# A change to a kernel

A Trainium2 kernel in Tile. Each change is traced through the code before it is run; then its result is given, and at the end why.

## The inputs

From the reference program:

~~~python
kernel_name = 'mk_adaln_d2_jaxref_r4_15f364'
~~~

The reference program's inputs, by name, type and shape:

~~~text
L0_attn_x: float32 [2, 1024, 512]
L0_attn_Wk: float32 [64, 512]
L0_attn_Wv: float32 [64, 512]
L0_attn_Wq: float32 [64, 512]
L0_attn_Wa_w: float32 [64, 512]
L0_attn_Wa_b: float32 [64]
L0_attn_lam: float32 [64]
L0_attn_norm_w: float32 [64]
L0_attn_Wo: float32 [512, 64]
L0_ffn_w_gate_up: float32 [4096, 512]
L0_ffn_w_proj: float32 [512, 2048]
L0_c: float32 [2, 512]
L0_wmod: float32 [512, 3072]
L1_attn_time_decay: float32 [512]
L1_attn_time_first: float32 [512]
L1_attn_time_mix_key: float32 [1, 1, 512]
L1_attn_time_mix_value: float32 [1, 1, 512]
L1_attn_time_mix_receptance: float32 [1, 1, 512]
L1_attn_Wk: float32 [512, 512]
L1_attn_Wv: float32 [512, 512]
L1_attn_Wr: float32 [512, 512]
L1_attn_Wo: float32 [512, 512]
L1_ffn_wq_gate: int32 [1408, 512]
L1_ffn_s_gate: float32 [1408]
L1_ffn_wq_up: int32 [1408, 512]
L1_ffn_s_up: float32 [1408]
L1_ffn_wq_down: int32 [512, 1408]
L1_ffn_s_down: float32 [512]
L1_c: float32 [2, 512]
L1_wmod: float32 [512, 3072]
~~~

## The kernel

This version passes the check below. Parts that the changes do not touch are left out, as marked.

~~~python
from contextlib import ExitStack
import concourse.bass as bass
import concourse.tile as tile
from concourse import mybir
from concourse.masks import make_identity
from concourse._compat import with_exitstack
F32 = mybir.dt.float32
BF16 = mybir.dt.bfloat16
F32R = mybir.dt.float32r
I32 = mybir.dt.int32
AF = mybir.ActivationFunctionType
ALU = mybir.AluOpType
PSUM = bass.MemoryType.PSUM
P = 128
B, S, D = 2, 1024, 512
ND = D // P
TT = 64
NC = S // TT
GT = 2
NG = NC // GT
TG = GT * TT
NTOK = GT * P
GF = 4
NTF = GF * P
LAG = 2
DS = 64
LEVELS = (1, 2, 4, 8, 16, 32)
# ... lines 28 to 31 left out
DH = D // 2
MC = 64
LN_EPS = 1e-5
F32_EPS = 1.1920928955078125e-07
@with_exitstack
def block_pair_kernel(ctx: ExitStack, tc: tile.TileContext, a: dict, out: bass.AP):
    nc = tc.nc
    def pool(stack, name, bufs=1, **kw):
        return stack.enter_context(tc.tile_pool(name=name, bufs=bufs, **kw))
    const = pool(ctx, "const")
    xpool = pool(ctx, "xpool")
    small = pool(ctx, "small", bufs=3)
# ... lines 44 to 46 left out
    def ct(shape, name, dt=F32, p=None):
        return (p or const).tile(shape, dt, tag=name, name=name)
    ident = ct([P, P], "ident")
# ... lines 50 to 54 left out
    bcols = bones[:, 0:P:TT]
# ... lines 56 to 69 left out
    mhalf = ct([P, 1], "mhalf")
# ... lines 71 to 76 left out
    x = [xs[:, c] for c in range(NC)]
    def load_x(c0, c1):
        for b in range(B):
            nc.sync.dma_start(
                xs[b * TT:(b + 1) * TT, c0:c1, :],
                a["x"][b, c0 * TT:c1 * TT, :].rearrange("(c t) n -> t c n", t=TT),
            )
    def small_vec(src, name, cols):
        t = ct([P, cols], name)
        nc.sync.dma_start(t, src.rearrange("(c p) -> p c", p=P))
        return t
    def twice(src, name):
        t = ct([P, 1], name)
        for b in range(B):
            nc.sync.dma_start(t[b * DS:(b + 1) * DS, :], src.unsqueeze(1))
        return t
    def cond(layer):
        cT = ct([P, ND, B], f"cT{layer}")
        nc.sync.dma_start(cT, a[f"c{layer}"].rearrange("(k p) b -> p k b", p=P))
        sc = ct([P, ND, B], f"sc{layer}")
        nc.scalar.activation(sc, cT, AF.Sigmoid)
        scp = ct([P, ND, MC], f"scp{layer}")
        nc.vector.memset(scp, 0.0)
        nc.vector.tensor_mul(scp[:, :, 0:B], sc, cT)
        return scp
    def load_wmod(wmp, layer, i, eng):
        halves = []
        for s in range(2):
            wm = wmp.tile([P, ND, DH], F32, tag="wm", name=f"wm{layer}_{i}_{s}", bufs=3)
            c0 = i * D + s * DH
            eng.dma_start(
                wm, a[f"wmod{layer}"][:, c0:c0 + DH].rearrange("(k p) n -> p k n", p=P)
            )
            halves.append(wm)
        return halves
    def mod_rows(wm, psp, tag, scp, name, tmp):
        ps = psp.tile([P, D], F32, tag=tag, name=f"ps_{name}")
        for s in range(2):
            for k in range(ND):
                r = k % 2 * MC
                nc.tensor.matmul(
                    ps[r:r + MC, s * DH:(s + 1) * DH], scp[:, k, :], wm[s][:, k, :],
                    start=(k < 2), stop=(k >= 2),
                )
        rows = tmp.tile([P, D], F32, tag="mrow", name=f"mrow_{name}")
        nc.scalar.copy(rows, ps)
        return rows
    def mod_cols(rows, psp, tag, name, plus_one):
        ps = psp.tile([P, ND, B], F32, tag=tag, name=f"pc_{name}")
        for d in range(ND):
            nc.tensor.matmul(
                ps[:, d, :], rows[:, d * P:(d + 1) * P], pick[:, 0:P:TT], start=True, stop=True
            )
        t = ct([P, ND * B], name)
        nc.vector.tensor_scalar_add(t, ps.rearrange("p d b -> p (d b)"), 1.0 if plus_one else 0.0)
        return t
    def mod_gate(rows, psp, tag, name, p):
        ps = psp.tile([P, D], F32, tag=tag, name=f"pg_{name}")
        nc.tensor.matmul(ps, pick, rows, start=True, stop=True)
        g = ct([P, D], name, p=p)
        mag = work.tile([P, D], F32, tag="mag", name=f"mag_{name}")
        nc.scalar.activation(mag, ps, AF.Abs)
        nc.vector.tensor_scalar_max(mag, mag, 0.25)
        nc.vector.tensor_scalar(g, ps, 0.0, 2.0, ALU.is_ge, ALU.mult)
        nc.vector.scalar_tensor_tensor(g, g, 1.0, mag, ALU.subtract, ALU.mult)
        return g
    def norm_tokens(g, tile_of, name):
        mv = small.tile([P, GF, 2], F32, tag="mvf", name=f"mv_{name}")
        for j in range(GF):
            st = small.tile([P, 6], F32, tag="st", name=f"st_{name}_{j}")
            nc.vector.bn_stats(st, x[GF * g + j])
            nc.vector.bn_aggr(mv[:, j, :], st)
        rstd = rsqrt(mv[:, :, 1], 1.0, "ln", GF, name)
# ... lines 150 to 181 left out
    def residual(c, po, rs, gate, name):
        t = work.tile([P, D], F32, tag="res", name=f"res_{name}_{c}")
        if rs is None:
            nc.vector.tensor_tensor(t, po, gate, ALU.mult)
        else:
            nc.vector.scalar_tensor_tensor(t, po, rs, gate, ALU.mult, ALU.mult)
        nc.gpsimd.tensor_tensor(x[c], x[c], t, ALU.subtract if name == "w" else ALU.add)
    def rsqrt(src, count, key, n, name):
        r = small.tile([P, n], F32, tag=f"irms_{key}", name=f"rs_{name}")
        nc.vector.tensor_scalar(r, src, 1.0 / count, eps[key], ALU.mult, ALU.add)
        nc.gpsimd.tensor_tensor(r, r, mhalf.to_broadcast([P, n]), ALU.pow)
        return r
    mods = {}
    with ExitStack() as la:
        wgu = [
            wts.tile([P, ND, 2, 4 * P], F32R, tag=f"wa{s}", name=f"wgu{s}") for s in range(4)
# ... lines 198 to 201 left out
        w0a = pool(sp, "w0a")
# ... lines 203 to 218 left out
        mdiag = ct([P, TT], "mdiag", I32, p=w0a)
        nc.vector.tensor_tensor(mdiag, cols, lane.to_broadcast([P, TT]), ALU.is_equal)
        ps_p = pool(sp, "ps_p", bufs=2, space=PSUM)
        ps_g = pool(sp, "ps_g", bufs=1, space=PSUM)
# ... lines 223 to 226 left out
        proj = work = pool(sp, "proj", bufs=1)
        pair = pool(sp, "pair", bufs=1)
        scan = pool(sp, "scan", bufs=2)
        step = pool(sp, "step", bufs=2)
        gms = [ct([P, GT * 3, TT], f"gm{z}", p=w0a) for z in range(2)]
        for gm in gms:
            nc.gpsimd.memset(gm, 0.0)
        eye = ct([P, TT], "eye", p=w0a)
        nc.vector.tensor_tensor(eye, ident[:, 0:TT], ident[:, TT:P], ALU.add)
        def both(to, weights, moving, start=True, stop=True, **kw):
            for b in range(B):
                rows = slice(b * DS, (b + 1) * DS)
                nc.tensor.matmul(
                    to[rows], weights[rows], moving[rows], start=start, stop=stop, **kw
                )
        def project(g):
            mv = small.tile([P, GT, 2], F32, tag="mv", name=f"mv_a_{g}")
            for j in range(GT):
                st = small.tile([P, 6], F32, tag="st", name=f"st_a_{g}_{j}")
                nc.vector.bn_stats(st, x[GT * g + j])
                nc.vector.bn_aggr(mv[:, j, :], st)
            rstd = rsqrt(mv[:, :, 1], 1.0, "ln", GT, f"a_{g}")
            off = small.tile([P, GT], F32, tag="off", name=f"off_a_{g}")
            nc.vector.scalar_tensor_tensor(off, mv[:, :, 0], -1.0, rstd, ALU.mult, ALU.mult)
            xns = []
            for j in range(GT):
                xn = work.tile([P, D], F32, tag="xn", name=f"xn_a_{g}_{j}", bufs=2)
                nc.scalar.activation(
                    xn, x[GT * g + j], AF.Identity, scale=rstd[:, j:j + 1], bias=off[:, j:j + 1]
                )
                xns.append(xn)
            hT = proj.tile([P, ND, GT, B, TT], F32, tag="hT", name=f"hTa_{g}")
            for d0 in range(0, ND, 2):
                pt = ps_p.tile([P, 2, GT, B, TT], F32, tag="pp", name=f"pt_a_{g}_{d0}")
                for e in range(2):
                    d = d0 + e
                    for j in range(GT):
                        nc.tensor.transpose(
                            pt[:, e, j].rearrange("p b t -> p (b t)"),
                            xns[j][:, d * P:(d + 1) * P], ident,
                        )
                    for b in range(B):
                        k = d * B + b
                        nc.scalar.activation(
                            hT[:, d, :, b], pt[:, e, :, b], AF.Identity,
                            scale=mods["ca0"][:, k:k + 1], bias=mods["sa0"][:, k:k + 1],
                        )
            pk = ps_p.tile([P, 3, TG], F32, tag="pp", name=f"pk_{g}")
            for i in range(3):
                for d in range(ND):
                    for b in range(B):
                        nc.tensor.matmul(
                            pk[b * DS:(b + 1) * DS, i, :].rearrange("p (j t) -> p j t", j=GT),
                            wkqa[:, d, i, :], hT[:, d, :, b],
                            start=(d == 0), stop=(d == ND - 1),
                        )
            sq = proj.tile([P, 2, TG], F32, tag="kqsq", name=f"kqsq_{g}")
            nc.scalar.activation(sq, pk[:, 0:2, :], AF.Square)
            al = proj.tile([P, TG], F32, tag="al", name=f"al_{g}", bufs=2)
            nc.scalar.activation(al, pk[:, 2, :], AF.Tanh, scale=0.5, bias=wab)
            nc.scalar.activation(al, al, AF.Exp, scale=clog, bias=clog)
            pv = ps_p.tile([P, GT, DS], F32, tag="pp", name=f"pv_{g}")
            for j in range(GT):
                for d in range(ND):
                    nc.tensor.matmul(
                        pv[:, j, :], hT[:, d, j].rearrange("p b t -> p (b t)"), wkqa[:, d, 3, :],
                        start=(d == 0), stop=(d == ND - 1),
                    )
            v = scan.tile([P, GT, DS], F32, tag="v", name=f"v_{g}", bufs=3)
            nc.scalar.copy(v, pv)
            pn = ps_p.tile([P, 2, B], F32, tag="pp", name=f"pn_{g}")
            for i in range(2):
                nc.tensor.matmul(pn[:, i, :], sq[:, i, :], bcols, start=True, stop=True)
            rt = small.tile([P, 2 * B], F32, tag="rt", name=f"rt_{g}")
            nc.vector.tensor_scalar_max(rt, pn.rearrange("p i b -> p (i b)"), 1e-24)
            nc.gpsimd.tensor_tensor(rt, rt, mhalf.to_broadcast([P, 2 * B]), ALU.pow)
            rb = proj.tile([P, 2 * B, DS], F32, tag="rb", name=f"rb_{g}")
            nc.scalar.copy(rb, rt.unsqueeze(2).to_broadcast([P, 2 * B, DS]))
            pr = ps_p.tile([P, 2, TG], F32, tag="pp", name=f"pr_{g}")
            for i in range(2):
                nc.tensor.matmul(
                    pr[:, i, :], rb[:, i * B:(i + 1) * B, :].rearrange("p b d -> p (b d)"), ident,
                    start=True, stop=True,
                )
            rn = proj.tile([P, 2, TG], F32, tag="rn", name=f"rn_{g}")
            nc.scalar.copy(rn, pr)
            kqr = proj.tile([P, 3, TG], F32, tag="kqr", name=f"kqr_{g}", bufs=3)
            nc.vector.tensor_tensor(kqr[:, 0:2], pk[:, 0:2], rn, ALU.mult)
            nc.vector.tensor_tensor(kqr[:, 2], kqr[:, 1], al, ALU.mult)
            return kqr, al, v
        def pairs(g, kqr, al, v):
            gm = gms[g % 2]
            kqv = kqr.rearrange("p i (j t) -> p i j t", j=GT)
            gmv = gm.rearrange("p (j i) t -> p j i t", j=GT)
            kl = pair.tile([P, GT, TT], F32, tag="kl", name=f"kl_{g}", bufs=2)
            klf = kl.rearrange("p j t -> p (j t)")
            nc.vector.scalar_tensor_tensor(
                klf, al, 1.0, kqr[:, 0], ALU.subtract, ALU.mult
            )
            pd = ps_g.tile([P, GT, TT], F32, tag="pg", name=f"pd_{g}")
            for j in range(GT):
                both(pd[:, j], kl[:, j], kqv[:, 1, j])
            nc.vector.copy_predicated(
                gmv[:, :, 2, :], mdiag.unsqueeze(1).to_broadcast([P, GT, TT]), pd
            )
            tot = al
            for h in LEVELS:
                nb = TT // (2 * h)
                ps = ps_g.tile([P, GT, 3, TT // 2], F32, tag="pg", name=f"pg_{g}_{h}")
                right = kqr.rearrange("p i (n two h) -> p i n two h", two=2, h=h)[:, :, :, 1, :]
                for j in range(GT):
                    both(
# ... lines 339 to 341 left out
                nc.vector.copy_predicated(
                    gm.rearrange("p i (n two h) -> p i n two h", two=2, h=h)[:, :, :, 1, :],
                    masks[h].rearrange("p (n h) -> p n h", h=h).unsqueeze(1).to_broadcast(
                        [P, GT * 3, nb, h]
# ... lines 346 to 350 left out
                nc.vector.tensor_tensor(
                    left, left, tv[:, :, 1].unsqueeze(2).to_broadcast([P, GT * nb, h]), ALU.mult
                )
                nc.vector.tensor_tensor(
                    right, right,
                    tv[:, :, 0].unsqueeze(1).unsqueeze(3).to_broadcast([P, 3, GT * nb, h]),
                    ALU.mult,
                )
                nxt = pair.tile([P, GT * nb], F32, tag=f"tot{h}", name=f"tot_{g}_{h}")
                nc.vector.tensor_tensor(nxt, tv[:, :, 0], tv[:, :, 1], ALU.mult)
                tot = nxt
            atot = scan.tile([P, GT], F32, tag="atot", name=f"atot_{g}")
            nc.vector.tensor_copy(atot, tot)
            pe = ps_g.tile([P, GT, 2, TT], F32, tag="pg", name=f"pe_{g}")
            for j in range(GT):
                both(pe[:, j, 0], kl[:, j], eye)
                both(pe[:, j, 1], gmv[:, j, 0], eye)
            kem = scan.tile([P, GT, 2, TT], F32, tag="kem", name=f"kem_{g}")
            nc.scalar.copy(kem, pe)
            im = pair.tile([P, GT, TT], F32, tag="im", name=f"im_{g}")
            nc.gpsimd.tensor_tensor(
                im, gmv[:, :, 0], eye.unsqueeze(1).to_broadcast([P, GT, TT]), ALU.add
            )
            pm2 = ps_g.tile([P, GT, TT], F32, tag="pg", name=f"pm2_{g}")
            for j in range(GT):
                both(pm2[:, j], gmv[:, j, 0], kem[:, j, 1])
            m2 = pair.tile([P, GT, TT], F32, tag="m2", name=f"m2_{g}")
            nc.scalar.copy(m2, pm2)
            pse = ps_g.tile([P, GT, TT], F32, tag="pg", name=f"pse_{g}")
            for j in range(GT):
                both(pse[:, j], m2[:, j], im[:, j])
            inv = scan.tile([P, GT, TT], F32, tag="inv", name=f"inv_{g}")
            nc.vector.tensor_tensor(inv, pse, im, ALU.add)
            return gmv, kqv, kem, inv, atot, v
        state = [None]
        def surprise(pe, name):
            t = "_t" if name[-1] == "t" else ""
            sq = step.tile([P, DS], F32, tag=f"sq{t}", name=f"sq_{name}")
            err = step.tile([P, 1], F32, tag=f"err{t}", name=f"err_{name}")
            th = step.tile([P, 1], F32, tag=f"th{t}", name=f"th_{name}")
            nc.scalar.activation(sq, pe, AF.Square, accum_out=err)
            nc.scalar.activation(th, err, AF.Tanh, scale=0.5 / (1.0 + 1e-6))
            return th
        def twice_residual(pu, th, w, name):
            z = "_t" if name[-1] == "t" else ""
            t = step.tile([P, DS], F32, tag=f"rt{z}", name=f"rt_{name}")
            nc.vector.scalar_tensor_tensor(t, w, -2.0, pu, ALU.mult, ALU.add)
            r = step.tile([P, DS], F32, tag=f"r{z}", name=f"r_{name}")
            nc.vector.scalar_tensor_tensor(r, pu, th, t, ALU.mult, ALU.add)
            return r
        def chunk_in(j, ops, name):
            gbv, kqd, kem, inv, atot, v = ops
            h = state[0]
            be = ps_u.tile([P, 2, DS], F32, tag="u", name=f"u_{name}")
            nc.tensor.matmul(
                be, ident, v[:, j].unsqueeze(1).to_broadcast([P, 2, DS]), start=True, stop=True
            )
            for i in range(2):
                both(be[:, i], kqd[:, i, j], h, start=False, skip_group_check=True)
            return be[:, 0], be[:, 1]
        def chunk_out(j, ops, w, yT, ysq, name):
            gbv, kqd, kem, inv, atot, v = ops
            h = state[0]
            ph = ps_c.tile([P, DS], F32, tag="c", name=f"ph_{name}")
            both(ph, kem[:, j, 0], w)
            hn = step.tile([P, DS], F32, tag="h", name=f"h_{name}")
            nc.vector.scalar_tensor_tensor(hn, h, atot[:, j:j + 1], ph, ALU.mult, ALU.add)
            state[0] = hn
            py = ps_o.tile([P, TT], F32, tag="o", name=f"py_{name}")
            both(py, h, kqd[:, 2, j], stop=False)
            both(py, w, gbv[:, j, 2], start=False)
            nc.scalar.copy(yT[:, j, :], py)
            nc.scalar.activation(ysq[:, j, :], py, AF.Square)
        miss = ct([P, NC], "miss", p=w0a)
        size = ct([P, NC], "size", p=w0a)
        def delta_chunk(c, j, ops, yT, ysq):
            gbv, kqd, kem, inv, atot, v = ops
            pu, pe = chunk_in(j, ops, f"{c}")
            b0 = step.tile([P, DS], F32, tag="b0", name=f"b0_{c}")
            nc.vector.tensor_copy(b0, pu)
            pw = ps_c.tile([P, DS], F32, tag="c", name=f"pw_{c}")
            both(pw, inv[:, j], b0)
            wa = step.tile([P, DS], F32, tag="wa", name=f"wa_{c}")
            nc.vector.tensor_copy(wa, pw)
            for o, i in ((pe, 1), (pu, 0)):
                both(o, gbv[:, j, i], wa, start=False, skip_group_check=True)
            r = twice_residual(pu, surprise(pe, f"{c}"), wa, f"{c}")
            pd = ps_c.tile([P, DS], F32, tag="c", name=f"pd_{c}")
            both(pd, inv[:, j], r)
            w = step.tile([P, DS], F32, tag="w", name=f"w_{c}")
            nc.vector.scalar_tensor_tensor(w, pd, 0.5, wa, ALU.mult, ALU.add)
            dw = step.tile([P, DS], F32, tag="dw", name=f"dw_{c}")
            nc.scalar.mul(dw, pd, 0.5)
            chunk_out(j, ops, w, yT, ysq, f"{c}")
            for o, i in ((pe, 1), (pu, 0)):
                both(o, gbv[:, j, i], dw, start=False, skip_group_check=True)
            r = twice_residual(pu, surprise(pe, f"{c}_t"), w, f"{c}_t")
            for t, to in ((r, miss), (w, size)):
                sq = step.tile([P, DS], F32, tag="sq_t", name=f"sq_{c}_{to.name}")
                nc.scalar.activation(sq, t, AF.Square, accum_out=to[:, c:c + 1])
        def general_chunk(c, j, ops, yT, ysq, gp):
            gbv, kqd, kem, inv, atot, v = ops
            pu, pe = chunk_in(j, ops, f"{c}_g")
            be0 = gp.tile([P, 2, DS], F32, tag="b0", name=f"b0_{c}_g")
            w = gp.tile([P, DS], F32, tag="w", name=f"w_{c}_g")
# ... lines 456 to 458 left out
            with tc.For_i(0, TT):
                be = ps_u.tile([P, 2, DS], F32, tag="u", name=f"u_{c}_s")
# ... lines 461 to 465 left out
                pd = ps_c.tile([P, DS], F32, tag="c", name=f"pd_{c}_s")
# ... lines 467 to 469 left out
        def attention_out(g, yT, ysq, name):
            pss = ps_o.tile([P, GT], F32, tag="o", name=f"pssy_{name}")
            for j in range(GT):
                both(pss[:, j:j + 1], ysq[:, j], ones)
            r = rsqrt(pss, DS, "rms_y", GT, f"y_{name}")
            for j in range(GT):
                po = ps_o.tile([P, D], F32, tag="o", name=f"poa_{name}_{j}")
                both(po, yT[:, j], wo)
                residual(GT * g + j, po, r[:, j:j + 1], mods["ga0"], "a")
        def scan_all(chunk, p, name):
            h = p.tile([P, DS], F32, tag="h", name=f"h_init{name}")
            nc.vector.memset(h, 0.0)
            state[0] = h
            ops = pairs(0, *project(0))
            modulation(1)
            ahead = project(1)
            for g in range(NG):
                yT = scan.tile([P, GT, TT], F32, tag="yT", name=f"yT_{g}{name}")
                ysq = scan.tile([P, GT, TT], F32, tag="ysq", name=f"ysq_{g}{name}")
                for j in range(GT):
                    chunk(GT * g + j, j, ops, yT, ysq)
                if g + 1 < NG:
                    ops = pairs(g + 1, *ahead)
                attention_out(g, yT, ysq, f"{g}{name}")
                if g + 2 < NG:
                    ahead = project(g + 2)
                modulation(2)
                quantize(ND)
# ... lines 498 to 503 left out
        wab = twice(a["wa_b"], "wab")
        nc.vector.tensor_scalar_mul(wab, wab, 0.5)
        clog = twice(a["lam"], "clog")
        nc.scalar.activation(clog, clog, AF.Exp, scale=-1.0)
# ... lines 508 to 518 left out
        def ternary(dst, src, psp, tag, name):
            def qt(tag):
                return qp.tile([P, 512], BF16, tag=tag, name=f"{tag}_{name}")
            st = qp.tile([P, 512], F32, tag="qst", name=f"qst_{name}")
# ... lines 523 to 527 left out
            pm = psp.tile([P, 512], F32, tag=tag, name=f"pm_{name}")
# ... lines 529 to 540 left out
        later += [(1, n) for n in ("sa1", "ca1", "ga1", "sb1", "cb1", "gb1")]
        def modulation(n):
            for layer, key in later[:n]:
                if key == "sa1":
                    mods["sc1"] = cond(1)
                i = ("sa", "ca", "ga", "sb", "cb", "gb").index(key[:2])
                sc = mods["sc1"] if layer else sc0
                rows = mod_rows(load_wmod(wmp, layer, i, nc.sync), ps_q, "q", sc, key, w0a)
                if key[0] == "g":
                    to = w0a if key == "ga0" else const if layer else w0
                    mods[key] = mod_gate(rows, ps_q, "q", key, to)
                else:
                    mods[key] = mod_cols(rows, ps_q, "q", key, key[0] == "c")
            del later[:n]
        blocks = [(d, s) for s in range(8) for d in range(ND)]
        def quantize(n):
            for d, s in blocks[:n]:
                ternary(
                    wgu[s % 4][:, d, s // 4, :],
                    a["wgu"][d * P:(d + 1) * P, s * 512:(s + 1) * 512], ps_q, "q", f"gu{d}_{s}",
                )
            del blocks[:n]
# ... lines 563 to 567 left out
        pf = ps_q.tile([1, 1], F32, tag="q", name="pf")
# ... lines 569 to 584 left out
        wp = [wpp.tile([P, 4, D], F32R, tag=f"wp{s}", name=f"wp{s}") for s in range(4)]
# ... lines 586 to 588 left out
        def ffn_norm(g):
            return norm_tokens(g, lambda j: ffn.tile(
                [P, D], F32, tag="xnf", name=f"xn_f_{g}_{j}", bufs=GF
            ), f"f_{g}")
        def ffn_parts(g, xns):
            hh = ffn.tile([P, ND, NTF], F32R, tag="hh", name=f"hh_{g}", bufs=1)
            hl = ffn.tile([P, ND, NTF], F32R, tag="hl", name=f"hl_{g}", bufs=1)
            modulated(
                xns, lambda shape, n: misc.tile(shape, F32, tag="gu", name=n),
                lambda shape, n: ffn.tile(shape, F32, tag="ht", name=n), "0", (hh, hl), f"f_{g}",
            )
            return hh, hl
        def ternary_ffn(g, parts, between):
            acc = ffn.tile([P, NTF], F32, tag="acc", name=f"acc_{g}", bufs=1)
            pos = [
                ps_o.tile([P, D], F32, tag=f"po{j}", name=f"pof_{g}_{j}") for j in range(GF)
            ]
            def project_out(i, *hs):
                for z, part in enumerate(hs):
                    for j in range(GF):
                        nc.tensor.matmul(
                            pos[j], part[:, j * P:(j + 1) * P], wp[i // 4][:, i % 4, :],
                            start=(i == 0 and z == 0), stop=(i == NH0 - 1 and z == 1),
                        )
            hs = []
            for i in range(NH0):
                gu = []
                for s in range(2):
                    o = misc.tile([P, NTF], F32, tag="gu", name=f"gu_{g}_{i}_{s}")
# ... lines 618 to 627 left out
                sg = ffn.tile([P, NTF], F32, tag="sg", name=f"sg_{g}_{i}")
# ... lines 629 to 632 left out
                h1 = ffn.tile([P, NTF], F32R, tag="h0h", name=f"h0h_{g}_{i}", bufs=LAG + 1)
                nc.scalar.copy(h1, h)
                h2 = ffn.tile([P, NTF], F32R, tag="h0l", name=f"h0l_{g}_{i}", bufs=LAG + 1)
# ... lines 636 to 638 left out
                else:
                    hq = ffn.tile([P, NTF], F32, tag="hq", name=f"hq_{g}_{i}", bufs=1)
# ... lines 641 to 652 left out
            pss = misc.tile([P, GF], F32, tag="gu", name=f"pssf_{g}")
# ... lines 654 to 661 left out
        HS = 4
        NS = -(-NH1 // HS)
# ... lines 664 to 670 left out
        def set_width(s):
            return min(HS, NH1 - s * HS)
        def gate_up(s, dt=F32R, name=""):
            return wts.tile([P, ND, 2, HS * P], dt, tag=f"wa{s}", name=f"wi{s}{name}")
        def down(s, dt=F32R, name=""):
            n = set_width(s)
            if s == NS - 1:
                return ffn.tile([P, n, D], dt, tag="wd", name=f"wdi{s}{name}", bufs=1)
            return wpp.tile([P, n, D], dt, tag=f"wp{s * 3}", name=f"wdi{s}{name}")
        def to_float(t, src, stage, col, junk, name):
            n = t.shape[-1]
            st = stage()[:, 0:n]
            nc.sync.dma_start(st, src)
            nc.scalar.activation(t, st, AF.Identity, bias=zp)
            if junk is not None:
                nc.scalar.activation(
                    junk[:, 0:n], t.bitcast(F32), AF.Square, accum_out=isize[:, col:col + 1]
                )
        def convert_gate_up(s, t, stage, junk=None):
            n = set_width(s) * P
            for d in range(ND):
                for z, key in enumerate(("wq_gate", "wq_up")):
                    to_float(
                        t[:, d, z, 0:n], a[key][d * P:(d + 1) * P, s * HS * P:s * HS * P + n],
                        stage, (s * ND + d) * 2 + z, junk, f"g{s}_{d}_{z}",
                    )
        def convert_down(i, wdi, stage, junk=None):
            to_float(
                wdi[i // HS][:, i % HS], a["wq_down"][i * P:(i + 1) * P, :], stage,
                NS * ND * 2 + i, junk, f"d{i}",
            )
        def int_parts(g, xns, split, name, pt_of, ht_of):
            if split and g % 2:
                hp = wts.tile([P, 2, ND, NTF], F32R, tag="wa3", name=f"hp_{g}{name}")
                hps = [hp[:, z] for z in range(2)]
            else:
                hps = [
                    wpp.tile(
                        [P, ND, NTF], F32R if split else F32, tag=f"wp{1 + z}", name=f"hp_{g}_{z}{name}"
                    ) for z in range(1 + split)
                ]
            modulated(xns, pt_of, ht_of, "1", hps, f"i_{g}{name}")
            return hps
        wkvr = []
        def load_w1(s):
            key = ("wk1", "wv1", "wr1", "wo1")[s]
            t = wpp.tile([P, ND, D], F32, tag=f"wp{s}", name=f"w1_{key}")
            nc.sync.dma_start(t, a[key].rearrange("(k p) n -> p k n", p=P))
            wkvr.append(t)
        HB = 2 * B
# ... lines 721 to 726 left out
        table, pts = [], []
        def exp(to, src, func=AF.Exp, scale=-1.0):
            with tc.issue_after(table[0].ins):
                nc.scalar.activation(to, src, func, scale=scale)
        def keys_values():
            kvt = wts.tile([P, 4 * HS * P * 2], F32, tag="wa3", name="kvt")
            nk, nv = HB * (TG + 1), HB * TG
            for z in range(2):
                o = z * (nk + 2 * nv)
                keys.append(kvt[:, o:o + nk].rearrange("p (r t) -> p r t", r=HB))
                vals.append(kvt[:, o + nk:o + nk + nv].rearrange("p (r t) -> p r t", r=HB))
                recs.append(
                    kvt[:, o + nk + nv:o + nk + 2 * nv].rearrange("p (r t) -> p r t", r=HB)
                )
                nc.gpsimd.memset(keys[z][:, :, 0:1], -1e38)
            stage.append(kvt[:, 2 * (nk + 2 * nv):2 * (nk + 2 * nv) + HS * P].bitcast(I32))
        def tokens(g):
            mv = small.tile([P, GT, 2], F32, tag="mv", name=f"mv_w_{g}")
            for j in range(GT):
                st = small.tile([P, 6], F32, tag="st", name=f"st_w_{g}_{j}")
# ... lines 747 to 749 left out
            off = small.tile([P, GT], F32, tag="off", name=f"off_w_{g}")
            nc.vector.scalar_tensor_tensor(off, mv[:, :, 0], -1.0, rstd, ALU.mult, ALU.mult)
            xns = []
            for j in range(GT):
                xn = qp.tile([P, D], F32, tag="qst", name=f"xn_w_{g}_{j}")
# ... lines 755 to 758 left out
            if g == 0:
                n = ND * B * (TG + 1)
                h0 = wts.tile([P, 4 * HS * P * 2], F32, tag="wa2", name="hT_w_0")
                hT = h0[:, 0:n].rearrange("p (r t) -> p r t", r=ND * B)
                diff = h0[:, n:n + ND * B * TG].rearrange("p (r t) -> p r t", r=ND * B)
            else:
                hT = at.tile([P, ND * B, TG + 1], F32, tag="hT", name=f"hT_w_{g}", bufs=2)
                diff = at.tile([P, ND * B, TG], F32, tag="diff", name=f"diff_{g}")
# ... lines 767 to 770 left out
            for d0 in range(0, ND, 2):
                pt = (pts[0] if pts else misc).tile(
# ... lines 773 to 791 left out
        def front(g, hT, diff):
            for i in range(3):
                xm = []
                for d, tag in enumerate(("q_ab", "q_sg", "q_sc", "q_m")):
                    t = qp.tile([P, B, TG], F32, tag=tag, name=f"xm_{g}_{i}_{d}")
# ... lines 797 to 802 left out
                for z in range(2):
                    ps = misc.tile([P, HB, TG], F32, tag="gu", name=f"pkvr_{g}_{i}_{z}")
# ... lines 805 to 825 left out
        def front_early():
            keys_values()
            return tokens(0)
# ... lines 829 to 854 left out
    with ExitStack() as lr:
# ... lines 856 to 861 left out
        exp(pos, pos, scale=1.0)
# ... lines 863 to 876 left out
        def flat(t):
            return t.rearrange("p r t -> p (r t)")
        def recurrence(g, z, rw):
            k, v, ez = keys[z], vals[z], recs[z]
            name = f"{g}_{z}"
            m = at.tile([P, HB, TG + 1], F32, tag="m", name=f"m_{name}", bufs=2)
# ... lines 883 to 886 left out
            dd = at.tile([P, HB, TG], F32, tag="dd", name=f"dd_{name}", bufs=2)
# ... lines 888 to 890 left out
            sv = at.tile([P, 2, HB, TG + 1], F32, tag="sv", name=f"sv_{name}")
            ee = at.tile([P, 2, HB, TG], F32, tag="ee", name=f"ee_{name}")
# ... lines 893 to 909 left out
            nd = at.tile([P, 2, HB, TG + 1], F32, tag="nd", name=f"nd_{name}", bufs=2)
# ... lines 911 to 931 left out
        def rwkv_out(g, rw):
            for j in range(GT):
                po = pw.tile([P, D], F32, tag="pw", name=f"pow_{g}_{j}")
                for c in range(ND):
                    for b in range(B):
                        nc.tensor.matmul(
                            po[b * TT:(b + 1) * TT], rw[:, c, b, j * TT:(j + 1) * TT],
                            wo1[:, c, :], start=(c == 0), stop=(c == ND - 1),
                        )
                residual(GT * g + j, po, None, mods["ga1"], "w")
# ... lines 942 to 948 left out
        sdn = w0.tile([P, D], F32, tag="gb0", name="sdn")
# ... lines 950 to 952 left out
        for g in range(NG):
            rw = at.tile([P, ND, B, TG], F32, tag="rw", name=f"rw_{g}")
# ... lines 955 to 961 left out
            if g < NS:
                junk = at.tile([P, HS * P], F32, tag="junk", name=f"junk_{g}")
                wgi.append(gate_up(g))
                convert_gate_up(g, wgi[g], lambda: stage[0], junk)
        xn2 = [
            at.tile([P, 2, D], F32, tag="hT", name=f"xn_i_{j}", bufs=2) for j in range(2)
        ]
        parts = int_parts(
            0, norm_tokens(0, lambda j: xn2[j // 2][:, j % 2], "i_0"), True, "",
            lambda shape, n: misc.tile(shape, F32, tag="gu", name=n),
            lambda shape, n: qp.tile(shape, F32, tag="qst", name=n),
        )
        wdi = [down(0)]
        for i in range(HS):
            junk = at.tile([P, HS * P], F32, tag="junk", name=f"junk_d{i}")
            convert_down(
                i, wdi, (lambda: stage[0]) if i % 2 else
                (lambda: w0.tile([P, D], I32, tag="gb0", name="ist_d")), junk
# ... lines 980 to 983 left out
    def int_stage():
        return ffn.tile([P, D], I32, tag="ist", name="ist", bufs=3)
    def gu_tile(shape, n):
        return misc.tile(shape, F32, tag="gu", name=n)
    def ht_tile(shape, n):
        return ffn.tile(shape, F32, tag="ht", name=n)
    def int_norm(g, name):
        return norm_tokens(g, lambda j: ffn.tile(
            [P, D], F32, tag="xnf", name=f"xn_i_{g}_{j}{name}", bufs=GF
        ), f"i_{g}{name}")
    def int_out(g, pos, name):
        for j in range(GF):
            c = GF * g + j
            o = ffn.tile([P, D], F32, tag="oi", name=f"oi_{c}{name}", bufs=GF)
# ... lines 998 to 1006 left out
    def int_ffn(g, parts, wgi, wdi, between, name):
        pos = [
            ps_o.tile([P, D], F32, tag=f"po{j}", name=f"poi_{g}_{j}{name}") for j in range(GF)
        ]
        last_part = len(parts) - 1
        def project_out(i, *hs):
            for z, part in enumerate(hs):
                for j in range(GF):
                    nc.tensor.matmul(
                        pos[j], part[:, j * P:(j + 1) * P], wdi[i // HS][:, i % HS, :],
                        start=(i == 0 and z == 0), stop=(i == NH1 - 1 and z == last_part),
                    )
        def project_last(i, *hs):
            for j in range(GF):
                for z, part in enumerate(hs):
                    nc.tensor.matmul(
                        pos[j], part[:, j * P:(j + 1) * P], wdi[i // HS][:, i % HS, :],
                        start=False, stop=(z == last_part),
                    )
        hs = []
        for i in range(NH1):
            gu = []
            for s in range(2):
                o = misc.tile([P, NTF], F32, tag="gu", name=f"gui_{g}_{i}_{s}{name}")
# ... lines 1031 to 1037 left out
            th = ffn.tile([P, NTF], F32, tag="th", name=f"th_{g}_{i}{name}", bufs=LAG + 2)
# ... lines 1039 to 1042 left out
            if last_part:
                h1 = ffn.tile([P, NTF], F32R, tag="h0h", name=f"h1h_{g}_{i}", bufs=LAG + 1)
                nc.scalar.copy(h1, h)
                h2 = ffn.tile([P, NTF], F32R, tag="h0l", name=f"h1l_{g}_{i}", bufs=LAG + 1)
# ... lines 1047 to 1057 left out
    NF = NC // GF
    wdi += [down(s) for s in range(1, NS)]
    for g in range(NF):
        later = []
        def between(i):
            if g == 0 and i + HS < NH1:
                junk = ffn.tile([P, D], F32, tag="ist", name=f"junk_e{i}", bufs=3)
                convert_down(i + HS, wdi, int_stage, junk)
            if g + 1 < NF:
                if i == NH1 - 5:
                    later.append(int_norm(g + 1, ""))
                if i == NH1 - 3:
                    later.append(int_parts(
                        g + 1, later.pop(), True, "", gu_tile, ht_tile
                    ))
# ... lines 1073 to 1077 left out
    pf = misc.tile([1, 1], F32, tag="gu", name="pfi")
# ... lines 1079 to 1097 left out
_SRC = {
# ... lines 1099 to 1115 left out
def kernel(**inputs):
# ... lines 1117 to 1121 left out
    for short, (name, transposed) in _SRC.items():
# ... lines 1123 to 1129 left out
        args[short] = nc.dram_tensor(
            f"in_{short}", v.shape, mybir.dt.from_np(v.dtype), kind="ExternalInput"
        ).ap()
    out = nc.dram_tensor("out_0", (B, S, D), F32, kind="ExternalOutput").ap()
# ... lines 1134 to 1138 left out
~~~

## The check

Each version is built for the chip and then run in the instruction-level simulator with its race detector on. The run must end, and the outputs must be finite and agree with the reference within bounds. A version can fail by a data race, a semaphore race, a deadlock, NaN or inf, wrong values, a read of memory that it has not written, or a refusal by the build. The simulator fills memory that was never written with NaN and refuses most reads of bytes that still belong to an earlier tile. Tile gives a tile its slot at its first write; tiles of one tag take their slots in the order in which the code first writes them, while other ready work may be reordered; a deadlock over slots is found when the kernel is built.

## Change 1, to the kernel above

~~~diff
--- before.py
+++ after.py
@@ -17,7 +17,8 @@
 TT = 64
 NC = S // TT
 GT = 2
-NG = NC // GT
+GROUPS = ((0, 2), (2, 2), (4, 4), (8, 4), (12, 4))
+GM = max(n for _, n in GROUPS)
 TG = GT * TT
 NTOK = GT * P
 GF = 4
@@ -228,7 +229,7 @@
         pair = pool(sp, "pair", bufs=1)
         scan = pool(sp, "scan", bufs=2)
         step = pool(sp, "step", bufs=2)
-        gms = [ct([P, GT * 3, TT], f"gm{z}", p=w0a) for z in range(2)]
+        gms = [ct([P, GM * 3, TT], f"gm{z}", p=w0a) for z in range(2)]
         for gm in gms:
             nc.gpsimd.memset(gm, 0.0)
         eye = ct([P, TT], "eye", p=w0a)
@@ -240,27 +241,29 @@
                     to[rows], weights[rows], moving[rows], start=start, stop=stop, **kw
                 )
         def project(g):
-            mv = small.tile([P, GT, 2], F32, tag="mv", name=f"mv_a_{g}")
-            for j in range(GT):
+            c0, n = GROUPS[g]
+            mv = small.tile([P, n, 2], F32, tag="mv", name=f"mv_a_{g}")
+            for j in range(n):
                 st = small.tile([P, 6], F32, tag="st", name=f"st_a_{g}_{j}")
-                nc.vector.bn_stats(st, x[GT * g + j])
+                nc.vector.bn_stats(st, x[c0 + j])
                 nc.vector.bn_aggr(mv[:, j, :], st)
-            rstd = rsqrt(mv[:, :, 1], 1.0, "ln", GT, f"a_{g}")
-            off = small.tile([P, GT], F32, tag="off", name=f"off_a_{g}")
+            rstd = rsqrt(mv[:, :, 1], 1.0, "ln", n, f"a_{g}")
+            off = small.tile([P, n], F32, tag="off", name=f"off_a_{g}")
             nc.vector.scalar_tensor_tensor(off, mv[:, :, 0], -1.0, rstd, ALU.mult, ALU.mult)
             xns = []
-            for j in range(GT):
+            for j in range(n):
                 xn = work.tile([P, D], F32, tag="xn", name=f"xn_a_{g}_{j}", bufs=2)
                 nc.scalar.activation(
-                    xn, x[GT * g + j], AF.Identity, scale=rstd[:, j:j + 1], bias=off[:, j:j + 1]
+                    xn, x[c0 + j], AF.Identity, scale=rstd[:, j:j + 1], bias=off[:, j:j + 1]
                 )
                 xns.append(xn)
-            hT = proj.tile([P, ND, GT, B, TT], F32, tag="hT", name=f"hTa_{g}")
-            for d0 in range(0, ND, 2):
-                pt = ps_p.tile([P, 2, GT, B, TT], F32, tag="pp", name=f"pt_a_{g}_{d0}")
-                for e in range(2):
+            hT = proj.tile([P, ND, n, B, TT], F32, tag="hT", name=f"hTa_{g}")
+            de = 4 // n
+            for d0 in range(0, ND, de):
+                pt = ps_p.tile([P, de, n, B, TT], F32, tag="pp", name=f"pt_a_{g}_{d0}")
+                for e in range(de):
                     d = d0 + e
-                    for j in range(GT):
+                    for j in range(n):
                         nc.tensor.transpose(
                             pt[:, e, j].rearrange("p b t -> p (b t)"),
                             xns[j][:, d * P:(d + 1) * P], ident,
@@ -271,28 +274,30 @@
                             hT[:, d, :, b], pt[:, e, :, b], AF.Identity,
                             scale=mods["ca0"][:, k:k + 1], bias=mods["sa0"][:, k:k + 1],
                         )
-            pk = ps_p.tile([P, 3, TG], F32, tag="pp", name=f"pk_{g}")
+            pk = ps_p.tile([P, 2, n * TT], F32, tag="pp", name=f"pk_{g}")
+            pa = ps_p.tile([P, n * TT], F32, tag="pp", name=f"pa_{g}")
             for i in range(3):
+                to = pk[:, i, :] if i < 2 else pa
                 for d in range(ND):
                     for b in range(B):
                         nc.tensor.matmul(
-                            pk[b * DS:(b + 1) * DS, i, :].rearrange("p (j t) -> p j t", j=GT),
+                            to[b * DS:(b + 1) * DS, :].rearrange("p (j t) -> p j t", j=n),
                             wkqa[:, d, i, :], hT[:, d, :, b],
                             start=(d == 0), stop=(d == ND - 1),
                         )
-            sq = proj.tile([P, 2, TG], F32, tag="kqsq", name=f"kqsq_{g}")
-            nc.scalar.activation(sq, pk[:, 0:2, :], AF.Square)
-            al = proj.tile([P, TG], F32, tag="al", name=f"al_{g}", bufs=2)
-            nc.scalar.activation(al, pk[:, 2, :], AF.Tanh, scale=0.5, bias=wab)
+            sq = proj.tile([P, 2, n * TT], F32, tag="kqsq", name=f"kqsq_{g}")
+            nc.scalar.activation(sq, pk, AF.Square)
+            al = proj.tile([P, n * TT], F32, tag="al", name=f"al_{g}", bufs=2)
+            nc.scalar.activation(al, pa, AF.Tanh, scale=0.5, bias=wab)
             nc.scalar.activation(al, al, AF.Exp, scale=clog, bias=clog)
-            pv = ps_p.tile([P, GT, DS], F32, tag="pp", name=f"pv_{g}")
-            for j in range(GT):
+            pv = ps_p.tile([P, n, DS], F32, tag="pp", name=f"pv_{g}")
+            for j in range(n):
                 for d in range(ND):
                     nc.tensor.matmul(
                         pv[:, j, :], hT[:, d, j].rearrange("p b t -> p (b t)"), wkqa[:, d, 3, :],
                         start=(d == 0), stop=(d == ND - 1),
                     )
-            v = scan.tile([P, GT, DS], F32, tag="v", name=f"v_{g}", bufs=3)
+            v = scan.tile([P, n, DS], F32, tag="v", name=f"v_{g}", bufs=3)
             nc.scalar.copy(v, pv)
             pn = ps_p.tile([P, 2, B], F32, tag="pp", name=f"pn_{g}")
             for i in range(2):
@@ -302,39 +307,40 @@
             nc.gpsimd.tensor_tensor(rt, rt, mhalf.to_broadcast([P, 2 * B]), ALU.pow)
             rb = proj.tile([P, 2 * B, DS], F32, tag="rb", name=f"rb_{g}")
             nc.scalar.copy(rb, rt.unsqueeze(2).to_broadcast([P, 2 * B, DS]))
-            pr = ps_p.tile([P, 2, TG], F32, tag="pp", name=f"pr_{g}")
+            pr = ps_p.tile([P, 2, n * TT], F32, tag="pp", name=f"pr_{g}")
             for i in range(2):
                 nc.tensor.matmul(
                     pr[:, i, :], rb[:, i * B:(i + 1) * B, :].rearrange("p b d -> p (b d)"), ident,
                     start=True, stop=True,
                 )
-            rn = proj.tile([P, 2, TG], F32, tag="rn", name=f"rn_{g}")
+            rn = proj.tile([P, 2, n * TT], F32, tag="rn", name=f"rn_{g}")
             nc.scalar.copy(rn, pr)
-            kqr = proj.tile([P, 3, TG], F32, tag="kqr", name=f"kqr_{g}", bufs=3)
-            nc.vector.tensor_tensor(kqr[:, 0:2], pk[:, 0:2], rn, ALU.mult)
+            kqr = proj.tile([P, 3, n * TT], F32, tag="kqr", name=f"kqr_{g}", bufs=3)
+            nc.vector.tensor_tensor(kqr[:, 0:2], pk, rn, ALU.mult)
             nc.vector.tensor_tensor(kqr[:, 2], kqr[:, 1], al, ALU.mult)
             return kqr, al, v
         def pairs(g, kqr, al, v):
-            gm = gms[g % 2]
-            kqv = kqr.rearrange("p i (j t) -> p i j t", j=GT)
-            gmv = gm.rearrange("p (j i) t -> p j i t", j=GT)
-            kl = pair.tile([P, GT, TT], F32, tag="kl", name=f"kl_{g}", bufs=2)
+            n = GROUPS[g][1]
+            gm = gms[g % 2][:, 0:3 * n]
+            kqv = kqr.rearrange("p i (j t) -> p i j t", j=n)
+            gmv = gm.rearrange("p (j i) t -> p j i t", j=n)
+            kl = pair.tile([P, n, TT], F32, tag="kl", name=f"kl_{g}", bufs=2)
             klf = kl.rearrange("p j t -> p (j t)")
             nc.vector.scalar_tensor_tensor(
                 klf, al, 1.0, kqr[:, 0], ALU.subtract, ALU.mult
             )
-            pd = ps_g.tile([P, GT, TT], F32, tag="pg", name=f"pd_{g}")
-            for j in range(GT):
+            pd = ps_g.tile([P, n, TT], F32, tag="pg", name=f"pd_{g}")
+            for j in range(n):
                 both(pd[:, j], kl[:, j], kqv[:, 1, j])
             nc.vector.copy_predicated(
-                gmv[:, :, 2, :], mdiag.unsqueeze(1).to_broadcast([P, GT, TT]), pd
+                gmv[:, :, 2, :], mdiag.unsqueeze(1).to_broadcast([P, n, TT]), pd
             )
             tot = al
             for h in LEVELS:
                 nb = TT // (2 * h)
-                ps = ps_g.tile([P, GT, 3, TT // 2], F32, tag="pg", name=f"pg_{g}_{h}")
+                ps = ps_g.tile([P, n, 3, TT // 2], F32, tag="pg", name=f"pg_{g}_{h}")
                 right = kqr.rearrange("p i (n two h) -> p i n two h", two=2, h=h)[:, :, :, 1, :]
-                for j in range(GT):
+                for j in range(n):
                     both(
                         ps[:, j].rearrange("p i (n h) -> p i n h", h=h), kl[:, j],
                         right[:, :, j * nb:(j + 1) * nb, :],
@@ -342,44 +348,44 @@
                 nc.vector.copy_predicated(
                     gm.rearrange("p i (n two h) -> p i n two h", two=2, h=h)[:, :, :, 1, :],
                     masks[h].rearrange("p (n h) -> p n h", h=h).unsqueeze(1).to_broadcast(
-                        [P, GT * 3, nb, h]
+                        [P, n * 3, nb, h]
                     ),
                     ps.rearrange("p j i (n h) -> p (j i) n h", h=h),
                 )
                 tv = tot.rearrange("p (n two) -> p n two", two=2)
                 left = klf.rearrange("p (n two h) -> p n two h", two=2, h=h)[:, :, 0, :]
                 nc.vector.tensor_tensor(
-                    left, left, tv[:, :, 1].unsqueeze(2).to_broadcast([P, GT * nb, h]), ALU.mult
+                    left, left, tv[:, :, 1].unsqueeze(2).to_broadcast([P, n * nb, h]), ALU.mult
                 )
                 nc.vector.tensor_tensor(
                     right, right,
-                    tv[:, :, 0].unsqueeze(1).unsqueeze(3).to_broadcast([P, 3, GT * nb, h]),
+                    tv[:, :, 0].unsqueeze(1).unsqueeze(3).to_broadcast([P, 3, n * nb, h]),
                     ALU.mult,
                 )
-                nxt = pair.tile([P, GT * nb], F32, tag=f"tot{h}", name=f"tot_{g}_{h}")
+                nxt = pair.tile([P, n * nb], F32, tag=f"tot{h}", name=f"tot_{g}_{h}")
                 nc.vector.tensor_tensor(nxt, tv[:, :, 0], tv[:, :, 1], ALU.mult)
                 tot = nxt
-            atot = scan.tile([P, GT], F32, tag="atot", name=f"atot_{g}")
+            atot = scan.tile([P, n], F32, tag="atot", name=f"atot_{g}")
             nc.vector.tensor_copy(atot, tot)
-            pe = ps_g.tile([P, GT, 2, TT], F32, tag="pg", name=f"pe_{g}")
-            for j in range(GT):
+            pe = ps_g.tile([P, n, 2, TT], F32, tag="pg", name=f"pe_{g}")
+            for j in range(n):
                 both(pe[:, j, 0], kl[:, j], eye)
                 both(pe[:, j, 1], gmv[:, j, 0], eye)
-            kem = scan.tile([P, GT, 2, TT], F32, tag="kem", name=f"kem_{g}")
+            kem = scan.tile([P, n, 2, TT], F32, tag="kem", name=f"kem_{g}")
             nc.scalar.copy(kem, pe)
-            im = pair.tile([P, GT, TT], F32, tag="im", name=f"im_{g}")
+            im = pair.tile([P, n, TT], F32, tag="im", name=f"im_{g}")
             nc.gpsimd.tensor_tensor(
-                im, gmv[:, :, 0], eye.unsqueeze(1).to_broadcast([P, GT, TT]), ALU.add
-            )
-            pm2 = ps_g.tile([P, GT, TT], F32, tag="pg", name=f"pm2_{g}")
-            for j in range(GT):
+                im, gmv[:, :, 0], eye.unsqueeze(1).to_broadcast([P, n, TT]), ALU.add
+            )
+            pm2 = ps_g.tile([P, n, TT], F32, tag="pg", name=f"pm2_{g}")
+            for j in range(n):
                 both(pm2[:, j], gmv[:, j, 0], kem[:, j, 1])
-            m2 = pair.tile([P, GT, TT], F32, tag="m2", name=f"m2_{g}")
+            m2 = pair.tile([P, n, TT], F32, tag="m2", name=f"m2_{g}")
             nc.scalar.copy(m2, pm2)
-            pse = ps_g.tile([P, GT, TT], F32, tag="pg", name=f"pse_{g}")
-            for j in range(GT):
+            pse = ps_g.tile([P, n, TT], F32, tag="pg", name=f"pse_{g}")
+            for j in range(n):
                 both(pse[:, j], m2[:, j], im[:, j])
-            inv = scan.tile([P, GT, TT], F32, tag="inv", name=f"inv_{g}")
+            inv = scan.tile([P, n, TT], F32, tag="inv", name=f"inv_{g}")
             nc.vector.tensor_tensor(inv, pse, im, ALU.add)
             return gmv, kqv, kem, inv, atot, v
         state = [None]
@@ -419,8 +425,8 @@
             py = ps_o.tile([P, TT], F32, tag="o", name=f"py_{name}")
             both(py, h, kqd[:, 2, j], stop=False)
             both(py, w, gbv[:, j, 2], start=False)
-            nc.scalar.copy(yT[:, j, :], py)
-            nc.scalar.activation(ysq[:, j, :], py, AF.Square)
+            nc.scalar.copy(yT[:, j % GT, :], py)
+            nc.scalar.activation(ysq[:, j % GT, :], py, AF.Square)
         miss = ct([P, NC], "miss", p=w0a)
         size = ct([P, NC], "size", p=w0a)
         def delta_chunk(c, j, ops, yT, ysq):
@@ -483,18 +489,23 @@
             ops = pairs(0, *project(0))
             modulation(1)
             ahead = project(1)
-            for g in range(NG):
-                yT = scan.tile([P, GT, TT], F32, tag="yT", name=f"yT_{g}{name}")
-                ysq = scan.tile([P, GT, TT], F32, tag="ysq", name=f"ysq_{g}{name}")
-                for j in range(GT):
-                    chunk(GT * g + j, j, ops, yT, ysq)
-                if g + 1 < NG:
+            for g, (c0, n) in enumerate(GROUPS):
+                outs = []
+                for c in range(c0, c0 + n):
+                    if c % GT == 0:
+                        z = c // GT
+                        yT = scan.tile([P, GT, TT], F32, tag="yT", name=f"yT_{z}{name}", bufs=4)
+                        ysq = scan.tile([P, GT, TT], F32, tag="ysq", name=f"ysq_{z}{name}", bufs=4)
+                        outs.append((z, yT, ysq))
+                    chunk(c, c - c0, ops, yT, ysq)
+                if g + 1 < len(GROUPS):
                     ops = pairs(g + 1, *ahead)
-                attention_out(g, yT, ysq, f"{g}{name}")
-                if g + 2 < NG:
+                for z, yT, ysq in outs:
+                    attention_out(z, yT, ysq, f"{z}{name}")
+                if g + 2 < len(GROUPS):
                     ahead = project(g + 2)
-                modulation(2)
-                quantize(ND)
+                modulation(n)
+                quantize(2 * n)
         load_x(0, GT)
         for key, i, eng in (("sa0", 0, nc.sync), ("ca0", 1, nc.scalar)):
             rows = mod_rows(load_wmod(wmp, 0, i, eng), ps_p, "pp", sc0, key, w0a)
~~~

### Trace

1. The diff, hunk by hunk.
 - Constants: `NG = NC // GT` is deleted. `GROUPS` (five groups of 2, 2, 4, 4, 4 chunks) and `GM` = 4 come in. `TG`, `NTOK`, `GF` stay.
 - `gms`: two tiles grow from 6 to 12 rows of 64 fp32.
 - `project`: loops and shapes go from `GT` to `n`. Tags touched: `mv`, `off`, `xn` (still `bufs=2`), `hT`, `pp`, `kqsq`, `al`, `v`, `rn`, `kqr`. The third plane of `pk` becomes a separate PSUM tile `pa`.
 - `pairs`: same substitution, with `gm` sliced to `3 * n` rows; tags `kl`, `pg`, `tot{h}`, `atot`, `kem`, `im`, `m2`, `inv`.
 - `chunk_out`: `yT` and `ysq` are indexed by `j % GT`.
 - `scan_all`: loops over `GROUPS`, with `yT`/`ysq` at `bufs=4`, `modulation(n)` and `quantize(2 * n)`.

2. PSUM sizes at n = 4. `pt` has de = 1, so 1·4·2·64·4 = 2048 B. `pk` is 2·256·4 = 2048 B, `pa` 1024 B, `pv` 1024 B and `pr` 2048 B. In `pairs`, `pe` is 4·2·64·4 = 2048 B and a level tile is 4·3·32·4 = 1536 B. Each fits one 2 KiB bank. At n = 2, de = 2 gives the old 2048 B `pt`. Three planes of `pk` would have needed 3072 B, which the split into `pa` avoids.

3. Does the split of `pk` jam `pp` (`bufs=2`)? `pk` holds one slot until `nc.vector.tensor_tensor(kqr[:, 0:2], pk, rn, ALU.mult)`. `pa` takes the other and is freed by the Tanh activation. Then `pv`, `pn` and `pr` take that slot in turn, each freed by one read: the `v` copy, the `rt` max and the `rn` copy. None of those reads needs `pk` released, so this closes.

4. Accumulation flags. In `pk`, plane 1's `start=(d == 0)` clears the written bits of plane 0 in its bank and quadrants. The Trainium skill's PSUM page says only the bits are cleared, not the data. Plane 0 has finished its eight matmuls by then, four for each half, and no later matmul adds to it. The two halves b = 0 and b = 1 lie in different quadrants, so they may interleave. No loss here.

5. Indices in `pairs`. `gms[g % 2][:, 0:3 * n]` has 6 rows for g = 0, 1 and 12 for g = 2, 3, 4. Are rows 6..11 initialised? `nc.gpsimd.memset(gm, 0.0)` covers the whole 12-row tile. When g = 2 reuses gm0, `pd` rewrites the diagonal of plane 2, and each level rewrites its masked cells, as for any earlier reuse. Part of the level `both` call is left out.

6. Counts in `scan_all`. Chunks: 0–1, 2–3, 4–7, 8–11, 12–15, sixteen in all. `modulation(n)` sums to 2+2+4+4+4 = 16, against 8·2 = 16 before. `quantize(2 * n)` sums to 32, against 8·4 = 32. A group of four makes two `yT` tiles, read after the chunks by `attention_out(z, ...)`; `bufs=4` holds both. With z = c // 2, `residual(GT * g + j, ...)` names the right chunks. This place is sound.

7. `xn` with n = 4. The question is whether two slots serve four simultaneously needed tiles. For g = 2, `xn_a_2_0` and `xn_a_2_1` take the two slots, and `xn_a_2_2` must wait until tile 0 is released. Tile 0's accessors include the transposes for d = 0, 1, 2 and 3. The first `pt` (d0 = 0) needs `xns[0..3]` before the activations `hT[:, d, :, b], pt[:, e, :, b]` can read all four j and free it.

8. Following that: transposes of tile 0 for d = 0 and 1 can write `pt_a_2_0` and `pt_a_2_1`, at most filling both `pp` slots. The d = 2 transpose needs a third `pt`, hence release of `pt_a_2_0`. That release needs the transpose of `xns[2]`, which needs tile 0's slot, which needs the d = 2 and d = 3 transposes of tile 0. The cycle is closed on every schedule. At n = 2, both xns fit and the cycle does not arise, so it is met at g = 2. This is a certain slot deadlock, provided tracing reaches the scheduler.

9. Does tracing reach it? Tile schedules on leaving the context, so all of the Python body must run first. `NG` was a module constant, and every use of it now needs another definition. In `scan_all` the old uses `range(NG)`, `g + 1 < NG` and `g + 2 < NG` are all replaced. In the `lr` block, though, the printed code has `for g in range(NG):` followed by `rw = at.tile([P, ND, B, TG], F32, tag="rw", name=f"rw_{g}")`. No hunk touches that loop.

10. Could another line define `NG`? The only printed definition is the deleted one. Lines 28 to 31 are left out; nothing printed indicates a second definition there, and the hunks add none. On the printed lines, the name lookup raises when the body reaches the `lr` block, before the context exits and before any slot is scheduled. The kernel is then never built.

11. SBUF growth, briefly: `kqr` 4608 B, `hT` 4096 B, `gms` 3072 B, `kem` and `yT`/`ysq` 2048 B each, plus smaller ones, near 24 KiB in all. The total cannot be formed because many tiles are in left-out lines. No verdict rests on it.

12. Weighing. Two faults stand. The undefined `NG` in the untouched `for g in range(NG):` stops tracing, so it is met first and ends the build. The `xn` ring of two with four live tiles would deadlock in the scheduler if `NG` were still defined in an unseen line. The forecast is a refusal at build, with deadlock the nearest alternative.

Verdict before the run: the build refuses it (chance of passing: 2 in 100).

### Result

The version was refused by the build.

~~~text
AssertionError: matmul output partition dimension mismatch: expected 256 (lhsT free dimension), but got 128
  line 1146, in kernel: block_pair_kernel(tc, args, out)
  line 574, in block_pair_kernel: scan_all(delta_chunk, step, "")
  line 506, in scan_all: ahead = project(g + 2)
  line 304, in project: nc.tensor.matmul(pn[:, i, :], sq[:, i, :], bcols, start=True, stop=True)
~~~

## Trying a fix

The message says 256 lhsT columns would need 256 output partitions, while `pn` has P = 128. The call is `ahead = project(g + 2)` at g = 0, so n = 4: `sq` became `[P, 2, n * TT]` and `sq[:, i, :]` holds 4·64 = 256 columns. The `sq` line set it off; `pn`, `rt`, `rb` and `ident` still serve 128 tokens. The norms need TG-token blocks, each transposed back into its columns of `pr`. Cutting in the norm path keeps groups of four. Two more slips lie behind it: steps 7 and 8 find the `xn` cycle, cured by normalising and transposing two chunks at a time; steps 9 and 10 find `NG` missing for the untouched `for g in range(NG):`, so its definition returns.

~~~diff
--- before.py
+++ after.py
@@ -18,4 +18,5 @@
 NC = S // TT
 GT = 2
+NG = NC // GT
 GROUPS = ((0, 2), (2, 2), (4, 4), (8, 4), (12, 4))
 GM = max(n for _, n in GROUPS)
@@ -251,28 +252,28 @@
             off = small.tile([P, n], F32, tag="off", name=f"off_a_{g}")
             nc.vector.scalar_tensor_tensor(off, mv[:, :, 0], -1.0, rstd, ALU.mult, ALU.mult)
-            xns = []
-            for j in range(n):
-                xn = work.tile([P, D], F32, tag="xn", name=f"xn_a_{g}_{j}", bufs=2)
-                nc.scalar.activation(
-                    xn, x[c0 + j], AF.Identity, scale=rstd[:, j:j + 1], bias=off[:, j:j + 1]
-                )
-                xns.append(xn)
             hT = proj.tile([P, ND, n, B, TT], F32, tag="hT", name=f"hTa_{g}")
-            de = 4 // n
-            for d0 in range(0, ND, de):
-                pt = ps_p.tile([P, de, n, B, TT], F32, tag="pp", name=f"pt_a_{g}_{d0}")
-                for e in range(de):
-                    d = d0 + e
-                    for j in range(n):
-                        nc.tensor.transpose(
-                            pt[:, e, j].rearrange("p b t -> p (b t)"),
-                            xns[j][:, d * P:(d + 1) * P], ident,
-                        )
-                    for b in range(B):
-                        k = d * B + b
-                        nc.scalar.activation(
-                            hT[:, d, :, b], pt[:, e, :, b], AF.Identity,
-                            scale=mods["ca0"][:, k:k + 1], bias=mods["sa0"][:, k:k + 1],
-                        )
+            for j0 in range(0, n, GT):
+                xns = []
+                for j in range(j0, j0 + GT):
+                    xn = work.tile([P, D], F32, tag="xn", name=f"xn_a_{g}_{j}", bufs=2)
+                    nc.scalar.activation(
+                        xn, x[c0 + j], AF.Identity, scale=rstd[:, j:j + 1], bias=off[:, j:j + 1]
+                    )
+                    xns.append(xn)
+                for d0 in range(0, ND, 2):
+                    pt = ps_p.tile([P, 2, GT, B, TT], F32, tag="pp", name=f"pt_a_{g}_{j0}_{d0}")
+                    for e in range(2):
+                        d = d0 + e
+                        for j in range(GT):
+                            nc.tensor.transpose(
+                                pt[:, e, j].rearrange("p b t -> p (b t)"),
+                                xns[j][:, d * P:(d + 1) * P], ident,
+                            )
+                        for b in range(B):
+                            k = d * B + b
+                            nc.scalar.activation(
+                                hT[:, d, j0:j0 + GT, b], pt[:, e, :, b], AF.Identity,
+                                scale=mods["ca0"][:, k:k + 1], bias=mods["sa0"][:, k:k + 1],
+                            )
             pk = ps_p.tile([P, 2, n * TT], F32, tag="pp", name=f"pk_{g}")
             pa = ps_p.tile([P, n * TT], F32, tag="pp", name=f"pa_{g}")
@@ -300,18 +301,28 @@
             v = scan.tile([P, n, DS], F32, tag="v", name=f"v_{g}", bufs=3)
             nc.scalar.copy(v, pv)
-            pn = ps_p.tile([P, 2, B], F32, tag="pp", name=f"pn_{g}")
-            for i in range(2):
-                nc.tensor.matmul(pn[:, i, :], sq[:, i, :], bcols, start=True, stop=True)
-            rt = small.tile([P, 2 * B], F32, tag="rt", name=f"rt_{g}")
-            nc.vector.tensor_scalar_max(rt, pn.rearrange("p i b -> p (i b)"), 1e-24)
-            nc.gpsimd.tensor_tensor(rt, rt, mhalf.to_broadcast([P, 2 * B]), ALU.pow)
-            rb = proj.tile([P, 2 * B, DS], F32, tag="rb", name=f"rb_{g}")
-            nc.scalar.copy(rb, rt.unsqueeze(2).to_broadcast([P, 2 * B, DS]))
+            m = n // GT
+            pn = ps_p.tile([P, m, 2, B], F32, tag="pp", name=f"pn_{g}")
+            for q in range(m):
+                for i in range(2):
+                    nc.tensor.matmul(
+                        pn[:, q, i, :], sq[:, i, q * TG:(q + 1) * TG], bcols,
+                        start=True, stop=True,
+                    )
+            rt = small.tile([P, m * 2 * B], F32, tag="rt", name=f"rt_{g}")
+            nc.vector.tensor_scalar_max(rt, pn.rearrange("p q i b -> p (q i b)"), 1e-24)
+            nc.gpsimd.tensor_tensor(rt, rt, mhalf.to_broadcast([P, m * 2 * B]), ALU.pow)
             pr = ps_p.tile([P, 2, n * TT], F32, tag="pp", name=f"pr_{g}")
-            for i in range(2):
-                nc.tensor.matmul(
-                    pr[:, i, :], rb[:, i * B:(i + 1) * B, :].rearrange("p b d -> p (b d)"), ident,
-                    start=True, stop=True,
-                )
+            for q in range(m):
+                rb = proj.tile([P, 2 * B, DS], F32, tag="rb", name=f"rb_{g}_{q}")
+                nc.scalar.copy(
+                    rb,
+                    rt[:, q * 2 * B:(q + 1) * 2 * B].unsqueeze(2).to_broadcast([P, 2 * B, DS]),
+                )
+                for i in range(2):
+                    nc.tensor.matmul(
+                        pr[:, i, q * TG:(q + 1) * TG],
+                        rb[:, i * B:(i + 1) * B, :].rearrange("p b d -> p (b d)"), ident,
+                        start=True, stop=True,
+                    )
             rn = proj.tile([P, 2, n * TT], F32, tag="rn", name=f"rn_{g}")
             nc.scalar.copy(rn, pr)
~~~

Every norm matmul now has 128 lhsT columns, and each block's reciprocal norms return to the same token columns. Two `xn` tiles are live at a time, and `pt` keeps one bank. The second `rb` waits only for two matmuls. `NG` serves the untouched loop. The main risk is SBUF: the change grows it by about 23 KiB, which the repair leaves unchanged, and the free space cannot be counted from the printed lines. Chance of passing: 62 in 100.

The patched version was refused by the build.

~~~text
ValueError: Not enough space for pool "general" with 1 kb per partition, max_allocated=0 in MemoryType.SB. There was 0.53125 kb per partition left
  Pool allocated at kernel.py:42
  line 1157, in kernel: block_pair_kernel(tc, args, out)
~~~

### A second try, on top of the first

The first try's partition fault is gone, and tracing ran through both scans and the `NG` loop. Now a fault it hid shows: pool "general" needs 1 kb, 0.53125 kb is left, so 0.46875 kb is missing; no other number is given. Groups of four enlarged `kqr`, `hT`, `gms`, `kem` and others, and the change also raised `yT` and `ysq` from the two bufs of `scan` to four. Each tile is 2·64·4 = 512 B, so the four added buffers take 2048 B. A group of four needs only two `yT` and two `ysq`, and its `attention_out` calls are written before the next group's first chunk. Returning both tags to two frees 2048 B and leaves the groups, the point of the change, intact.

~~~diff
--- before.py
+++ after.py
@@ -506,6 +506,6 @@
                     if c % GT == 0:
                         z = c // GT
-                        yT = scan.tile([P, GT, TT], F32, tag="yT", name=f"yT_{z}{name}", bufs=4)
-                        ysq = scan.tile([P, GT, TT], F32, tag="ysq", name=f"ysq_{z}{name}", bufs=4)
+                        yT = scan.tile([P, GT, TT], F32, tag="yT", name=f"yT_{z}{name}")
+                        ysq = scan.tile([P, GT, TT], F32, tag="ysq", name=f"ysq_{z}{name}")
                         outs.append((z, yT, ysq))
                     chunk(c, c - c0, ops, yT, ysq)
~~~

The free space becomes 2.53125 kb, and 1.53125 kb remains after "general". Two slots cannot jam: the third `yT` waits for `attention_out` reads whose inputs are complete without any later chunk. Remaining risks are a pool opened after "general" in a left-out line and a fault that only scheduling or the simulator can show, such as a slot cycle in the enlarged modulation or quantisation batches. Chance of passing: 77 in 100.

The patched version passed the check.

The run confirms that the kernel builds and passes with groups of four; it was not run on a chip. The patch cures both refusals. It gives up the two extra `yT` and `ysq` slots and four-chunk transposes. The `xn` and `NG` hunks were not tested alone. "no other number is given" is false: the message also gives `max_allocated=0`. "tracing ran through both scans" rested partly on left-out lines.

## Why change 1 failed

Without DoubleRow, the build requires a matmul's output partition count to equal the free dimension of `lhsT`, as its message states for this one. In the original kernel `TG = GT * TT` = 128 kept the norm matmuls within that rule. A second rule showed once the first was met: SBUF pools open together must fit the space left per partition. Before the change, `yT` and `ysq` used the `scan` default of two slots and the tiles were sized for two chunks.

On a chip. The build refuses this version, so no program exists and nothing reaches a chip.

The trace in hindsight. The forecast outcome, a refusal by the build, was reached by a wrong cause. Step 12's "so it is met first" is false: `project(2)` is traced inside `scan_all`, before the `lr` loop. Its alternative, a scheduler deadlock if `NG` were defined in an unseen line, is false too, because the refused matmul ends tracing before any slot is scheduled.

Steps 2 and 3 sized and ordered the PSUM tiles but tested no stationary operand's width. Step 10 rested on left-out lines 28 to 31 defining no `NG`, which the results do not settle. Step 11 estimated the SBUF growth and let no verdict rest on it, yet space was the second refusal.

The patched version defines `NG` again and keeps n = 4 with only two `xn` tiles live at a time. The cycle of steps 7 and 8 was never run by itself.

To carry over. When a change widens a tile that feeds a matmul as its stationary operand, recompute that operand's free size at the largest new group and compare it with the output's partitions, including in matmul lines the diff leaves untouched. Then weigh the SBUF growth, with every raised `bufs`, as a risk of its own.
